# Start-up reordering: warm-up matmuls, an earlier expert-bias path, a split W2 load, later Pool constants and a two-step first rotary product

A Trainium2 kernel in raw Bass, reviewed for correctness before it was run.

## The reference

~~~python
import numpy as np
import jax
import jax.numpy as jnp
def _softmax(x, axis=-1):
    return jax.nn.softmax(x, axis=axis)
def _gelu(x):
    return jax.nn.gelu(x, approximate=True)
def _silu(x):
    return jax.nn.silu(x)
def _sigmoid(x):
    return jax.nn.sigmoid(x)
def _layernorm(x, axis=-1, eps=1e-05):
    m = jnp.mean(x, axis=axis, keepdims=True)
    v = jnp.var(x, axis=axis, keepdims=True)
    return (x - m) / jnp.sqrt(v + eps)
def _scatter_add(tgt, idx, src, axis=0):
    return tgt.at[idx].add(src)
def _segment_sum(src, seg, n):
    return jax.ops.segment_sum(src, seg, n)
kernel_name = 'mk_seq_preln_d1_jaxref_r8_f1b352'
def setup_inputs(seed: int=0):
    np.random.seed(seed)
    _w = jnp.asarray
    def _L0_attn_setup():
        import jax, jax.numpy as jnp
        import numpy as np
        import math
        S = 128
        EPS = 1e-05
        def _rope_seq(x):
            B, L, two, s = x.shape
            half = s // 2
            pos = jnp.arange(L, dtype=jnp.float32)[:, None]
            inv_freq = 10000.0 ** (jnp.arange(half, dtype=jnp.float32) / half)
            sinusoid = pos[..., None] * inv_freq[None, None, :]
            sin = jnp.sin(sinusoid)
            cos = jnp.cos(sinusoid)
            x1, x2 = jnp.split(x, 2, axis=-1)
            return jnp.concatenate([x1 * cos - x2 * sin, x2 * cos + x1 * sin], axis=-1)
        key = jax.random.key(seed)
        ks = jax.random.split(key, 8)
        B, L, D = (8, 128, 128)
        E = 2 * D
        x = jax.random.normal(ks[0], (B, L, D), dtype=jnp.float32)
        g = jnp.ones((1,), dtype=jnp.float32)
        uv_w = jax.random.normal(ks[1], (2 * E + S, D), dtype=jnp.float32) * 0.02
        gamma = jax.random.uniform(ks[2], (2, S), dtype=jnp.float32)
        beta = jax.random.uniform(ks[3], (2, S), dtype=jnp.float32)
        w_rel = jax.random.uniform(ks[4], (2 * L - 1,), dtype=jnp.float32)
        o_w = jax.random.normal(ks[5], (D, E), dtype=jnp.float32) * 0.02
        res_scale = jnp.ones((D,), dtype=jnp.float32)
        return {'x': x, 'g': g, 'uv_w': uv_w, 'gamma': gamma, 'beta': beta, 'w_rel': w_rel, 'o_w': o_w, 'res_scale': res_scale}
    _L0_attn_in = _L0_attn_setup()
    def _L0_ffn_setup():
        import jax, jax.numpy as jnp
        import numpy as np
        B, S, H, F, E, K = (4, 512, 128, 512, 8, 2)
        LN_EPS = 1e-05
        key = jax.random.key(seed)
        kx, kr, k1, k2 = jax.random.split(key, 4)
        x = jax.random.normal(kx, (B, S, H), dtype=jnp.float32)
        gamma = jnp.ones((H,), jnp.float32)
        beta = jnp.zeros((H,), jnp.float32)
        Wr = jax.random.normal(kr, (H, E), jnp.float32) * 0.02
        br = jnp.zeros((E,), jnp.float32)
        W1 = jax.random.normal(k1, (E, H, F), jnp.float32) * (1.0 / np.sqrt(H))
        b1 = jnp.zeros((E, F), jnp.float32)
        W2 = jax.random.normal(k2, (E, F, H), jnp.float32) * (1.0 / np.sqrt(F))
        b2 = jnp.zeros((E, H), jnp.float32)
        return {'x': x, 'gamma': gamma, 'beta': beta, 'Wr': Wr, 'br': br, 'W1': W1, 'b1': b1, 'W2': W2, 'b2': b2}
    _L0_ffn_in = _L0_ffn_setup()
    _d = {'L0_attn_x': _L0_attn_in['x'], 'L0_attn_g': _L0_attn_in['g'], 'L0_attn_uv_w': _L0_attn_in['uv_w'], 'L0_attn_gamma': _L0_attn_in['gamma'], 'L0_attn_beta': _L0_attn_in['beta'], 'L0_attn_w_rel': _L0_attn_in['w_rel'], 'L0_attn_o_w': _L0_attn_in['o_w'], 'L0_attn_res_scale': _L0_attn_in['res_scale'], 'L0_ffn_gamma': _L0_ffn_in['gamma'], 'L0_ffn_beta': _L0_ffn_in['beta'], 'L0_ffn_Wr': _L0_ffn_in['Wr'], 'L0_ffn_br': _L0_ffn_in['br'], 'L0_ffn_W1': _L0_ffn_in['W1'], 'L0_ffn_b1': _L0_ffn_in['b1'], 'L0_ffn_W2': _L0_ffn_in['W2'], 'L0_ffn_b2': _L0_ffn_in['b2']}
    _x0 = _d['L0_attn_x']
    _d['L0_attn_x'] = jax.random.normal(jax.random.fold_in(jax.random.key(seed), 1), (8, 512, 128), dtype=_x0.dtype)
    del _x0
    return _d
def reference(L0_attn_x, L0_attn_g, L0_attn_uv_w, L0_attn_gamma, L0_attn_beta, L0_attn_w_rel, L0_attn_o_w, L0_attn_res_scale, L0_ffn_gamma, L0_ffn_beta, L0_ffn_Wr, L0_ffn_br, L0_ffn_W1, L0_ffn_b1, L0_ffn_W2, L0_ffn_b2):
    def _L0_attn_ref(x, g, uv_w, gamma, beta, w_rel, o_w, res_scale):
        import jax, jax.numpy as jnp
        import numpy as np
        import math
        S = 128
        EPS = 1e-05
        def _rope_seq(x):
            B, L, two, s = x.shape
            half = s // 2
            pos = jnp.arange(L, dtype=jnp.float32)[:, None]
            inv_freq = 10000.0 ** (jnp.arange(half, dtype=jnp.float32) / half)
            sinusoid = pos[..., None] * inv_freq[None, None, :]
            sin = jnp.sin(sinusoid)
            cos = jnp.cos(sinusoid)
            x1, x2 = jnp.split(x, 2, axis=-1)
            return jnp.concatenate([x1 * cos - x2 * sin, x2 * cos + x1 * sin], axis=-1)
        B, L, D = x.shape
        E = (uv_w.shape[0] - S) // 2
        sqrt_s = math.sqrt(S)
        norm = jnp.linalg.norm(x, axis=-1, keepdims=True) * D ** (-0.5)
        xn = x / jnp.maximum(norm, EPS) * g
        uv = jax.nn.silu(xn @ uv_w.T)
        u = uv[..., :E]
        v = uv[..., E:2 * E]
        base = uv[..., 2 * E:]
        base = base[:, :, None, :] * gamma[None, None] + beta
        base = _rope_seq(base)
        q = base[:, :, 0]
        k = base[:, :, 1]
        qk = jnp.einsum('bis,bjs->bij', q, k)
        idx = jnp.arange(L)[None, :] - jnp.arange(L)[:, None] + (L - 1)
        qk = qk + w_rel[idx][None]
        kernel = jnp.square(jax.nn.relu(qk / sqrt_s))
        out = u * jnp.einsum('bij,bje->bie', kernel, v)
        out = out @ o_w.T
        return x * res_scale + out
    def _L0_ffn_ref(x, gamma, beta, Wr, br, W1, b1, W2, b2):
        import jax, jax.numpy as jnp
        import numpy as np
        B, S, H, F, E, K = (4, 512, 128, 512, 8, 2)
        LN_EPS = 1e-05
        residual = x
        mu = jnp.mean(x, axis=-1, keepdims=True)
        var = jnp.var(x, axis=-1, keepdims=True)
        xn = (x - mu) * jax.lax.rsqrt(var + LN_EPS) * gamma + beta
        probs = jax.nn.softmax(xn @ Wr + br, axis=-1)
        scores, idx = jax.lax.top_k(probs, K)
        def expert_fn(w):
            W1_e, b1_e, W2_e, b2_e = w
            return jax.nn.relu(xn @ W1_e + b1_e) @ W2_e + b2_e
        full = jax.lax.map(expert_fn, (W1, b1, W2, b2))
        full = jnp.moveaxis(full, 0, 2)
        c = jnp.einsum('ef,efh->eh', jax.nn.relu(b1), W2) + b2
        c_total = c.sum(axis=0)
        sel_full = jnp.take_along_axis(full, idx[..., None], axis=2)
        c_sel = c[idx]
        output = jnp.sum(scores[..., None] * (sel_full - c_sel + c_total), axis=2)
        return residual + output
    x = L0_attn_x
    x = x + _L0_attn_ref(_layernorm(x, axis=-1), L0_attn_g, L0_attn_uv_w, L0_attn_gamma, L0_attn_beta, L0_attn_w_rel, L0_attn_o_w, L0_attn_res_scale)
    x = x + _L0_ffn_ref(_layernorm(x, axis=-1), L0_ffn_gamma, L0_ffn_beta, L0_ffn_Wr, L0_ffn_br, L0_ffn_W1, L0_ffn_b1, L0_ffn_W2, L0_ffn_b2)
    return x
_drawn_inputs = setup_inputs
def setup_inputs(seed=0):
    import zlib
    import numpy as np
    out = dict(_drawn_inputs(seed))
    spreads = {'L0_attn_res_scale': (1.0, 0.2),
     'L0_ffn_gamma': (1.0, 0.2),
     'L0_ffn_beta': (0.0, 0.1),
     'L0_ffn_br': (0.0, 0.1),
     'L0_ffn_b1': (0.0, 0.1),
     'L0_ffn_b2': (0.0, 0.1)}
    factors = {}
    for name, (base, spread) in spreads.items():
        noise = np.random.default_rng([zlib.crc32(name.encode()), seed]).standard_normal(out[name].shape)
        drawn = base * np.exp(spread * noise) if base else spread * noise
        out[name] = jnp.asarray(drawn.astype(out[name].dtype))
    for name, factor in factors.items():
        out[name] = (out[name] * factor).astype(out[name].dtype)
    return out
~~~

## The kernel before

This version passed the check below.

Parts that the change does not touch are left out, as marked.

~~~python
import concourse.bass as bass
from concourse import mybir
from contextlib import ExitStack
BATCH, L, D, S, E = 8, 512, 128, 128, 256
NE, F, TOPK = 8, 512, 2
P = 128
T = L // P
NT = BATCH * T
ROWS = BATCH * L
REGION = ROWS + P
SLOTS = NE * REGION + P
NSLOT = 16
FIRST, OLD = 5, 6
NA = FIRST * L * TOPK // P - (NE - 1)
NB1 = (OLD * L * TOPK - NA * P + NE * (P - 1)) // P
NB2 = ((OLD + 1) * L * TOPK - NA * P + NE * (P - 1)) // P
LV = 3
NBLK = ROWS * TOPK // P + NE - 1
NB = NBLK - NA
RW = D + 2
NOWHERE = ROWS * TOPK + 808
EPS = 1e-5
POOL_A, POOL0, ROPE, SOFT, TOP, POS = 9, 22, 4, 10, 3, 6
SEG_AT = 8
TABA, TAIL_AT, TABB = 16, 2, 22
HALF = S // 2
PARTS = ((0, 0), (0, 1), (1, 0))
MID_AT, XN_AT, ROUTER_AT, EXP_AT, PREFIX_AT, COUNT_AT = 2, 3, 5, 7, 8, 10
SCATTER_AT, TAILS_AT, ADD_AT, RES_AT = 11, 29, 61, 4
WROW = F + D + T
def build_layer(nc, x, g, uv_w, gamma, beta, w_rel, o_w, res_scale, ffn_gamma, ffn_beta,
                Wr, br, W1, b1, W2, b2, rope_cos, rope_sin, out):
    f32, f32r, u32, i32 = mybir.dt.float32, mybir.dt.float32r, mybir.dt.uint32, mybir.dt.int32
    ALU = mybir.AluOpType
    ACT = mybir.ActivationFunctionType
    AX = mybir.AxisListType.X
    slots = nc.dram_tensor("slots", [SLOTS, RW], f32).ap()
    y2 = nc.dram_tensor("y2", [ROWS * TOPK, D], f32).ap()
    w_long = nc.dram_tensor("w_long", [1, 3 * P], f32).ap()
    NREL = w_rel.shape[1]
    ctx = ExitStack()
    with ctx:
        def sb(name, shape, dt=f32):
            return ctx.enter_context(nc.sbuf_tensor(name, shape, dt))
        def sem(name):
            return ctx.enter_context(nc.semaphore(name))
        def ps(name, shape):
            return ctx.enter_context(nc.psum_tensor(name, shape, f32))
        B_xT, B_m = ps("B_xT", [P, 512]), ps("B_m", [P, 512])
        B_uv, B_S, B_o = ps("B_uv", [P, 1024]), ps("B_S", [P, 2, 512]), ps("B_o", [P, 1024])
        B_T = (B_xT[:, 0:P], B_S[:, 0, 0:P])
        B_h = (B_uv[:, 0:F], B_uv[:, F:2 * F])
        B_y = (B_o[:, 0:D], B_o[:, 512:512 + D])
        ident = sb("ident", [P, P])
        flip = sb("flip", [P, P])
        ones = sb("ones", [P, P])
        before = sb("before", [P, P])
        minus_half = sb("minus_half", [P, 2 * T])
# ... lines 59 to 70 left out
        G = sb("G", [P, 2, 2 * P], f32r)
# ... lines 72 to 74 left out
        g_col = sb("g_col", [P, 1])
        cosT = sb("cosT", [P, L])
        sinT = sb("sinT", [P, L])
        res_rep = sb("res_rep", [P, D])
# ... lines 79 to 82 left out
        W1s = sb("W1s", [P, NE, WROW])
        W2s = sb("W2s", [P, NE * F])
        b1_rows = sb("b1_rows", [NE * T, P])
        b1_min = sb("b1_min", [P, NE * T])
        c_rows = sb("c_rows", [2 * NE + 1, D])
# ... lines 88 to 117 left out
        K = sb("K", [P, T, L])
# ... lines 119 to 181 left out
        s_w_row, s_ld_rope, s_ld_rep, s_ld_w1 = sem("bias_row_filled"), sem("rope_loaded"), sem("rep_loaded"), sem("w1_loaded")
        s_ld_w2, s_ld_b2 = sem("w2_loaded"), sem("b2_loaded")
        s_ld_g, s_ld_affine, s_ld_last = sem("g_loaded"), sem("ffn_affine_loaded"), sem("last_bias_loaded")
        s_pool0 = sem("pool_constants")
        s_wT_ps, s_wT = sem("weights_transposed_psum"), sem("weights_transposed")
        s_b1_ps, s_b1 = sem("b1T_ps"), sem("b1T_step")
        s_c_ps, s_c_rows, s_d_ps, s_d = sem("c_rows_ps"), sem("c_rows_ready"), sem("d_ps"), sem("d_ready")
        x_loaded = sem("x_loaded")
# ... lines 190 to 192 left out
        proj_ps, silu_done = sem("proj_ps"), sem("silu_done")
        scaled, rope_step = sem("base_scaled"), sem("rope_step")
        s_ps, k_step = sem("scores_ps"), sem("k_step")
        av_ps, gated, ow_ps, x1_ready = sem("av_ps"), sem("gated"), sem("ow_ps"), sem("x1_ready")
# ... lines 197 to 222 left out
        def tok(b):
            return bass.ds(b * T, T)
        def apart(eng):
            eng.sem_inc(takes_wait[eng.engine], 1)
        def pipeline(eng):
            def at(t):
                return [b if 0 <= b < BATCH else None for b in (t + 2, t + 1, t, t - 1)] + [t]
            for t in range(1, BATCH):
                yield at(t)
        def loads_of(n):
            return 16 * (n // NSLOT + 1)
        def puts_below(k, end):
            return 16 * len(range(k, end, NSLOT))
        def y2_rows(b):
            return y2[b * L * TOPK:(b + 1) * L * TOPK, :].rearrange("(t p k) d -> p t (k d)", p=P, k=TOPK)
        def out_rows(b):
            return out[b, :, :].rearrange("(t p) d -> p t d", p=P)
        def zero_tails(eng, experts):
            for e in experts:
                row = eng.value_load(tail_pos[0:1, e:e + 1], min_val=0, max_val=SLOTS - 2 * P)
                eng.dma_start(slots[bass.ds(row, P), :], zrow[:, :]).then_inc(tails, 16)
        @block.sync
        def _(sp):
            def load_x(b):
                if b > 0:
                    sp.wait_ge(x_loaded, 16 * b)
                sp.dma_start(x_all[:, b * T:(b + 1) * T, :],
                             x[b, :, :].rearrange("(t p) d -> p t d", p=P)).then_inc(x_loaded, 16)
            load_x(0)
            sp.dma_start(uvw_raw[:, :, :], uv_w.rearrange("(c p) d -> p c d", p=P)).then_inc(s_ld_uvw, 16)
            with nc.allow_non_contiguous_dma(reason="128 words each, once"):
                sp.dma_start(g_col[:, :], g.partition_broadcast(P)).then_inc(s_ld_g, 16)
                sp.dma_start(b1_rows[:, :], b1.rearrange("e (c p) -> (e c) p", p=P)).then_inc(s_ld_b1, 16)
                load_x(1)
                sp.dma_start(cosT[:, :], rope_cos).then_inc(s_ld_rope, 16)
                for lo, hi in ((0, HALF), (HALF, 0)):
                    sp.dma_start(sinT[lo:lo + HALF, :], rope_sin[hi:hi + HALF, :]).then_inc(s_ld_rope, 16)
                sp.dma_start(W2s[:, :].rearrange("p (e c d) -> p e c d", e=NE, c=T),
                             W2.rearrange("e (c p) d -> p e c d", p=P)).then_inc(s_ld_w2, 16)
                for rep, vector in ((res_rep, res_scale), (br_rep, br)):
                    sp.dma_start(rep[:, :], vector.partition_broadcast(P)).then_inc(s_ld_rep, 16)
                load_x(2)
                sp.dma_start(wr_sb[:, :], Wr).then_inc(s_ld_affine, 16)
                sp.dma_start(fg_col[:, :], ffn_gamma.rearrange("(d a) -> d a", a=1)).then_inc(s_ld_affine, 16)
                sp.dma_start(fb_col[:, :], ffn_beta.rearrange("(d a) -> d a", a=1)).then_inc(s_ld_affine, 16)
            sp.dma_start(c_rows[NE + 1:2 * NE + 1, :], b2).then_inc(s_ld_b2, 16)
            sp.dma_start(W1s[:, :, 0:F],
                         W1.rearrange("e h f -> h e f")).then_inc(s_ld_w1, 16)
            for b in range(3, BATCH):
                load_x(b)
            sp.wait_ge(s_pool0, POOL0)
            sp.dma_start(slots[NE * REGION:SLOTS, :], zrow[:, :]).then_inc(dump_zeroed, 16)
            def copy_rows(b):
                sp.wait_ge(xs2_ready, b + 1)
                after(sp, scattered[b % 2], 16 * TOPK * T * (b // 2))
                sp.dma_start(rows[:, b % 2, 1, :, 0:D], rows[:, b % 2, 0, :, 0:D]).then_inc(xn_copied[b % 2], 16)
            for b in range(BATCH - 1):
                copy_rows(b)
            def load_block(n):
                k = n % NSLOT
# ... lines 283 to 332 left out
        def _(pool):
            pool.memset(ones[:, :], 1.0).then_inc(s_pool0, 1)
            pool.memset(ident[:, :], 0.0).then_inc(s_pool0, 1)
            pool.memset(eye8[:, :, :], 0.0).then_inc(s_pool0, 1)
            pool.memset(flip[:, :], 0.0).then_inc(s_pool0, 1)
            pool.memset(minus_half[:, :], -0.5).then_inc(s_pool0, 1)
            pool.wait_ge(s_pool0, 5)
            pool.affine_select(out=ident[:, :], in_=ident[:, :], compare_op=ALU.not_equal, fill=1.0,
                               base=0, pattern=[[-1, P]], channel_multiplier=1).then_inc(s_pool0, 1)
            pool.affine_select(out=before[:, :], in_=ones[:, :], compare_op=ALU.is_gt, fill=0.0,
                               base=0, pattern=[[1, P]], channel_multiplier=-1).then_inc(s_pool0, 1)
            pool.affine_select(out=eye8[:, :, :], in_=eye8[:, :, :], compare_op=ALU.not_equal, fill=1.0,
# ... lines 345 to 347 left out
            def later_constants():
# ... lines 349 to 351 left out
                pool.memset(taken[:, 0:1], 0.0).then_inc(s_pool0, 1)
                pool.iota(iota8[:, :], [[1, NE]], 0, 0, allow_small_or_imprecise_dtypes=True).then_inc(s_pool0, 1)
                pool.iota(region8[:, :], [[REGION, NE]], 0, 0, allow_small_or_imprecise_dtypes=True).then_inc(s_pool0, 1)
                pool.iota(blk_id[:, :], [[1, NBLK]], 0, 0, allow_small_or_imprecise_dtypes=True).then_inc(s_pool0, 1)
                pool.iota(blk128[:, :], [[P, NBLK]], 0, 0, allow_small_or_imprecise_dtypes=True).then_inc(s_pool0, 1)
                pool.iota(dest[:, :, :], [[1, TOPK], [TOPK * P, T]], 0, TOPK,
                          allow_small_or_imprecise_dtypes=True).then_inc(s_pool0, 1)
                pool.wait_ge(s_pool0, POOL_A + 9)
                pool.affine_select(out=upto[:, :, :], in_=upto[:, :, :], compare_op=ALU.is_ge, fill=0.0,
# ... lines 361 to 367 left out
                pool.wait_ge(s_pool0, POOL0)
            def ln1_pow(b):
                pool.wait_ge(ln1_var, b + 1)
                after(pool, z_ready, b)
# ... lines 372 to 377 left out
                                   ALU.mult).then_inc(res_step, 1)
                pool.wait_ge(res_step, 2 * b + 1)
                after(pool, x1_ready, b)
                pool.tensor_tensor(res[:, :, :], z[:, q % 2], x_all[:, tok(b), :], ALU.add).then_inc(res_step, 1)
            def ln2_pow(b):
                pool.wait_ge(ln2_var, b + 1)
                pool.tensor_tensor(rs2[:, :, :], pw2[:, :, :],
                                   minus_half[:, :].rearrange("p (a t) -> p a t", a=2),
                                   ALU.pow).then_inc(ln2_rstd, 1)
            def scatter_tile(b, q, c):
                if c == 0:
                    pool.wait_ge(pos_step, POS * (b + 1))
                    pool.wait_ge(soft_step, SOFT * (b + 1))
                    pool.wait_ge(xn_copied[b % 2], 16 * (b // 2 + 1))
                pool.indirect_dma_start(
                    out=slots, out_offset=bass.IndirectOffsetOnAxis(ap=pos[:, q % 2, c:c + 1], axis=0),
                    in_=rows[:, q % 2, c // T, c % T, :], in_offset=None).then_inc(scattered[b % 2], 16)
            def scatter(b, q):
                for c in range(TOPK * T):
                    scatter_tile(b, q, c)
            ln1_pow(0)
            later_constants()
            ln1_pow(1)
            pool.wait_ge(s_ld_rep, 16 * 2)
            ln1_pow(2)
            residual(0, 0)
            for n, p, a, r, q in pipeline(pool):
                if a is not None and n is not None:
                    residual(a, q)
                if r is not None:
                    ln2_pow(r)
                if n is not None:
                    ln1_pow(n)
                if r is not None and r > 0 and n is not None:
                    scatter(r - 1, q)
                if a == BATCH - 2:
                    residual(a, q)
                    scatter(r - 1, q)
                if a == BATCH - 1:
                    scatter(r - 1, q)
            ln2_pow(BATCH - 1)
            scatter(BATCH - 2, BATCH - 2)
            def put(n):
                k = n % NSLOT
# ... lines 422 to 431 left out
        def _(act):
            act.dma_start(w_row[:, 0:NREL], w_rel).then_inc(s_ld_skew, 16)
            act.dma_start(ow_raw[:, :], o_w).then_inc(s_ld_uvw, 16)
            act.wait_ge(s_pool0, 1)
            nc.scalar.activation(xnT[:, 0:1], ones[:, 0:1], ACT.Silu).then_inc(s_act0, 1)
            act.wait_ge(s_w_row, 1)
            act.dma_start(w_long, w_row[:, :]).then_inc(s_ld_skew, 16)
# ... lines 439 to 442 left out
            act.wait_ge(s_ld_skew, 32)
            act.dma_start(w_skew[:, :], bass.AP(tensor=w_long.tensor, offset=0,
                                                ap=[[1, P], [1, 2 * P]])).then_inc(s_ld_skew, 16)
            def evac_xT(b, q):
# ... lines 447 to 449 left out
            def silu(b, n, q):
                act.wait_ge(proj_ps, 3 * b + n + 1)
                if n == 0:
                    after(act, scaled, 2 * b)
                if n == 1:
                    after(act, gated, b - 1)
# ... lines 456 to 460 left out
            def evac_xnT(b):
                act.wait_ge(xnT_ps, b + 1)
                after(act, logit_ps, b)
                after(act, s_ld_affine, 0 if b else 48)
                nc.scalar.activation(xnT[:, :], B_m[:, :], ACT.Identity, bias=fb_col[:, :],
                                     scale=fg_col[:, :]).then_inc(xnT_ready, 1)
            def exps(b):
# ... lines 468 to 488 left out
            def squares(b, j):
                act.wait_ge(s_ps, 4 * b + j + 1)
                after(act, k_step, 8 * b + 2 * j - 2)
                after(act, s_ld_last, 0 if b else 16)
                nc.scalar.activation(s_rel[:, j % 2, :], B_S[:, j % 2, :], ACT.Relu, bias=w_last[:, :]).then_inc(k_step, 1)
                if j == 0:
                    after(act, av_ps, b)
                act.wait_ge(k_step, 8 * b + 2 * j + 1)
                nc.scalar.activation(K[:, j, :], s_rel[:, j % 2, :], ACT.Square).then_inc(k_step, 1)
            def scale_base(b):
# ... lines 499 to 501 left out
                for k in range(2):
                    nc.scalar.activation(gbase[:, k, :], base2[:, :], ACT.Identity, bias=gb[:, 1, k:k + 1],
                                         scale=gb[:, 0, k:k + 1]).then_inc(scaled, 1)
            def residual_of_ffn(i):
                act.wait_ge(sc2_ready, i // T + 1)
# ... lines 507 to 582 left out
                    weights_of(n + 2)
                if n >= 2:
                    weighted(n - 2)
                if n + 2 < NBLK:
                    block_input(n + 2)
                if n == XN_AT:
                    evac_xnT(BATCH - 1)
                if n % 2 == 0 and RES_AT <= n < RES_AT + 2 * NT:
                    residual_of_ffn((n - RES_AT) // 2)
                if n == EXP_AT:
                    exps(BATCH - 1)
            for k in range(NSLOT):
                act.wait_ge(blk_stored[k], puts_below(k, NBLK))
            for t in (1, 3):
                act.dma_start(fin[BATCH - 1][:, t].rearrange("p k d -> p (k d)"),
                              y2_rows(BATCH - 1)[:, t, :]).then_inc(late_loaded[t], 16)
            for t in (1, 3):
                act.wait_ge(late_step, 2 * t + 2)
                act.dma_start(out_rows(BATCH - 1)[:, t, :], acc[:, (BATCH - 1) * T + t, :]).then_inc(stored, 16)
        @block.tensor
        def _(te):
            te.wait_ge(s_pool0, POOL_A)
            te.wait_ge(s_ld_uvw, 32)
            for c in range(4):
                last = nc.tensor.transpose(B_uv[:, c * P:(c + 1) * P], uvw_raw[:, c, :], ident[:, :])
            nc.tensor.transpose(B_uv[:, 4 * P:5 * P], uvw_raw[:, 4, :], ident[:, :])
            for c in range(2):
                last = nc.tensor.transpose(B_uv[:, 640 + c * P:768 + c * P], ow_raw[:, c * P:(c + 1) * P], ident[:, :])
            last.then_inc(s_wT_ps, 1)
            te.wait_ge(s_ld_b1, 16)
            nc.tensor.transpose(B_m[:, 0:NE * T], b1_rows[:, :], ident[0:NE * T, 0:NE * T]).then_inc(s_b1_ps, 1)
            def bias_window():
                te.wait_ge(s_ld_skew, 48)
                for s in range(2):
                    d = 1 - s
                    last = nc.tensor.matmul(B_o[:, s * P:(s + 1) * P], w_skew[:, d * P:(d + 1) * P], flip[:, :],
                                            start=True, stop=True)
                last.then_inc(s_wT_ps, 1)
            def constant_rows(experts):
                if 0 in experts:
                    te.wait_ge(s_b1, 4)
                    te.wait_ge(s_ld_w2, 16)
                for e in experts:
                    for c in range(T):
                        i = e * T + c
                        last = nc.tensor.matmul(B_m[0:NE + 1, P:2 * P], b1_cols[:, i, :], W2s[:, i * D:(i + 1) * D],
                                                start=(i == 0), stop=(i == NE * T - 1))
                if NE - 1 in experts:
                    last.then_inc(s_c_ps, 1)
            def constants_of(h):
                if h == 0:
                    te.wait_ge(s_c_rows, 1)
                    te.wait_ge(s_pool0, POOL0)
                    te.wait_ge(s_ld_b2, 16)
                after(te, s_d, h)
                for i in range(4):
                    last = nc.tensor.matmul(B_m[:, i * D:(i + 1) * D], own[:, 4 * h + i, :], c_rows[:, :],
                                            start=True, stop=True)
                last.then_inc(s_d_ps, 1)
            def transpose_x(b):
                after(te, silu_done, 3 * b - 2)
                for t in range(T):
                    te.wait_ge(xs_ready, T * b + t + 1)
                    last = nc.tensor.transpose(B_xT[:, t * P:(t + 1) * P], xs[:, t, :], ident[:, :])
                last.then_inc(xT_ps, 1)
            def project_base(b, q):
                te.wait_ge(xT_split, b + 1)
                for k, (w_part, x_part) in enumerate(PARTS):
                    last = nc.tensor.matmul(B_xT[:, :], uvT[:, w_part, 4 * P:5 * P], xT[:, q % 2, x_part, :],
                                            start=(k == 0), stop=(k == len(PARTS) - 1))
                last.then_inc(proj_ps, 1)
            def project_u(b, q):
                after(te, silu_done, 3 * b)
                for c in range(2):
                    for k, (w_part, x_part) in enumerate(PARTS):
                        last = nc.tensor.matmul(B_uv[:, c * 512:(c + 1) * 512], uvT[:, w_part, c * P:(c + 1) * P],
                                                xT[:, q % 2, x_part, :], start=(k == 0), stop=(k == len(PARTS) - 1))
                last.then_inc(proj_ps, 1)
            def project_v(b, q):
                te.wait_ge(silu_done, 3 * b + 2)
                for t in range(T):
                    for k, (x_part, w_part) in enumerate(PARTS):
                        last = nc.tensor.matmul(B_uv[:, t * E:(t + 1) * E], xT[:, q % 2, x_part, t * P:(t + 1) * P],
                                                uvT[:, w_part, E:2 * E], start=(k == 0), stop=(k == len(PARTS) - 1))
                last.then_inc(proj_ps, 1)
            def scores(b):
                te.wait_ge(rope_step, ROPE * (b + 1))
                for j in range(T):
                    if not isinstance(b, int) or 4 * b + j >= 2:
                        te.wait_ge(k_step, 8 * b + 2 * j - 3)
                    varies = (2 - j) * P
                    last = nc.tensor.matmul(B_S[:, j % 2, :], qk[:, 1, j * P:(j + 1) * P], qk[:, 0, :],
                                            start=True, stop=True)
                    if varies > 0:
                        for part in range(2):
                            last = nc.tensor.matmul(B_S[:, j % 2, L - varies:], ident_r[:, :], G[:, part, 0:varies],
                                                    start=False, stop=(part == 1), skip_group_check=True)
                    last.then_inc(s_ps, 1)
            def attend(b, q, tiles):
# ... lines 682 to 684 left out
                for j in tiles:
                    te.wait_ge(k_step, 8 * b + 2 * j + 2)
                    for c in range(2):
                        last = nc.tensor.matmul(B_o[:, c * 512:(c + 1) * 512], v2[:, q % 2, j, c * P:(c + 1) * P],
                                                K[:, j, :], start=(j == 0), stop=(j == T - 1))
                if T - 1 in tiles:
                    last.then_inc(av_ps, 1)
            def output(b):
                te.wait_ge(gated, b + 1)
                for t in range(T):
                    for c in range(2):
                        last = nc.tensor.matmul(B_o[:, t * P:(t + 1) * P], go[:, c, t * P:(t + 1) * P], owT[:, c, :],
                                                start=(c == 0), stop=(c == 1))
                last.then_inc(ow_ps, 1)
            def transpose_xn(b, q):
# ... lines 700 to 703 left out
                for t in range(T):
                    last = nc.tensor.transpose(B_m[:, t * P:(t + 1) * P], rows[:, q % 2, 0, t, 0:D], ident[:, :])
                last.then_inc(xnT_ps, 1)
            def router(b):
                te.wait_ge(xnT_ready, b + 1)
                for t in range(T):
                    last = nc.tensor.matmul(B_m[:, t * NE:(t + 1) * NE], xnT[:, t * P:(t + 1) * P], wr_sb[:, :],
                                            start=True, stop=True)
                last.then_inc(logit_ps, 1)
            def prefix(b):
                te.wait_ge(top_step, TOP * (b + 1))
                nc.tensor.matmul(B_m[:, 0:T * NE], before_r[:, :], sel[:, :, :], start=True, stop=False)
                for t in range(T - 1):
                    nc.tensor.matmul(B_m[:, (t + 1) * NE:T * NE], ones_r[:, :],
                                     sel[:, t, :].unsqueeze(1).broadcast_to([P, T - 1 - t, NE]),
                                     start=False, stop=False, skip_group_check=True)
                last = nc.tensor.matmul(B_m[:, 0:T * NE], ones_r[:, :], selcum[:, :].unsqueeze(1).broadcast_to([P, T, NE]),
                                        start=False, stop=True)
                last.then_inc(prefix_ps, 1)
            def count(i, batches):
                te.wait_ge(pos_step, POS * batches)
                nc.tensor.matmul(B_m[:, 0:NE], ones_r[:, :], selcum[:, :], start=True, stop=True).then_inc(cnt_ps, 1)
            def block_rows(n):
                te.wait_ge(blk_loaded[n % NSLOT], loads_of(n))
# ... lines 728 to 730 left out
                if n == 1:
                    te.wait_ge(k_step, 8 * BATCH - 3)
                nc.tensor.transpose(B_T[n % 2], xb[:, n % NSLOT, 0:D], ident[:, :]).then_inc(xbT_ps, 1)
            def hidden(n):
                te.wait_ge(W1c_ready, n + 1)
                te.wait_ge(xbT_ready, n + 1)
                after(te, h_ready, n - 1)
                for c in range(T):
                    last = nc.tensor.matmul(B_h[n % 2][:, c * P:(c + 1) * P], W1c[n % 4][:, c * P:(c + 1) * P],
                                            xbT[:, n % 2, :], start=True, stop=True)
                last.then_inc(h_ps, 1)
            def expert_out(n):
                w = te.value_load(w_tab[0:1, n:n + 1], min_val=0, max_val=(NE - 1) * F)
                te.wait_ge(h_ready, n + 1)
                after(te, yd_ready, n - 1)
                if n == 0:
                    te.wait_ge(x1_ready, BATCH)
                for c in range(T):
                    last = nc.tensor.matmul(B_y[n % 2], hT[:, n % 2, c * P:(c + 1) * P],
                                            W2s[:, bass.ds(w + c * D, D)], start=(c == 0), stop=(c == T - 1))
                last.then_inc(y_ps, 1)
            transpose_x(0)
            bias_window()
            te.wait_ge(s_wT, 2)
            project_base(0, 0)
            project_u(0, 0)
            constant_rows((0, 1))
            project_v(0, 0)
            constant_rows((2,))
            te.wait_ge(s_wT, 4)
            scores(0)
            transpose_x(1)
            constant_rows((3, 4))
            project_base(1, 1)
            project_u(1, 1)
            constant_rows((5, 6, 7))
            attend(0, 0, (0, 1))
            constants_of(0)
            transpose_x(2)
            attend(0, 0, (2,))
            constants_of(1)
            attend(0, 0, (3,))
            project_v(1, 1)
            project_base(2, 2)
            output(0)
            for n, p, a, r, q in pipeline(te):
                if a == BATCH - 2:
                    count(0, FIRST)
                if a == BATCH - 1:
                    count(1, OLD)
# ... lines 781 to 827 left out
        def _(dve):
            def chain(s, total, b):
                count = [0]
                def link(ins, wait=True):
                    count[0] += 1
                    assert count[0] <= total
                    ins.then_inc(s, 1)
                    if wait:
                        dve.wait_ge(s, total * b + count[0])
                return link
            tt, ts, stt = nc.vector.tensor_tensor, nc.vector.tensor_scalar, nc.vector.scalar_tensor_tensor
            cp, red = nc.vector.tensor_copy, nc.vector.tensor_reduce
            def scan_constants():
                dve.wait_ge(s_pool0, POOL_A)
                cp(ones_r[:, :], ones[:, :])
                cp(before_r[:, :], before[:, :])
                ts(selcum[:, :], ones[:, 0:NE], 0.0, None, ALU.mult).then_inc(s_dve0, 1)
            def bias_row():
                dve.wait_ge(s_ld_skew, 16)
                cp(w_row[:, NREL:], w_row[:, NREL - 1:NREL].broadcast_to([1, 3 * P - NREL])).then_inc(s_w_row, 1)
            def weights_high():
                dve.wait_ge(s_wT_ps, 1)
                cp(uvT[:, 0, :], B_uv[:, 0:640]).then_inc(s_wT, 1)
            def weights_low():
                dve.wait_ge(s_wT, 1)
                tt(uvT[:, 1, :], B_uv[:, 0:640], uvT[:, 0, :].bitcast(f32), ALU.subtract)
                cp(owT[:, :, :], B_uv[:, 640:896].rearrange("p (c d) -> p c d", c=2)).then_inc(s_wT, 1)
            def expert_bias():
                dve.wait_ge(s_b1_ps, 1)
                ts(d_b1[:, :, D:D + T], B_m[:, 0:NE * T].rearrange("p (e c) -> p e c", e=NE), -1.0, None,
                   ALU.mult).then_inc(s_b1, 1)
                ts(b1_min[:, :], B_m[:, 0:NE * T], 0.0, None, ALU.min).then_inc(s_b1, 1)
                ts(b1_cols[:, :, NE:NE + 1].rearrange("p i m -> p (i m)"), B_m[:, 0:NE * T], 0.0, None,
                   ALU.max).then_inc(s_b1, 1)
                dve.wait_ge(s_b1, 2)
# ... lines 863 to 866 left out
            def bias_window():
                dve.wait_ge(s_wT_ps, 2)
                cp(ident_r[:, :], ident[:, :])
                dve.wait_ge(s_ld_last, 16)
                ts(G[:, 0, :], B_o[:, 0:2 * P], w_last[:, :], None, ALU.subtract).then_inc(s_wT, 1)
# ... lines 872 to 879 left out
                link(last)
                apart(dve)
                for t in range(T):
                    last = nc.vector.bn_aggr(mv1[:, t, :], st1[:, t, :])
                link(last)
                ts(pw1[:, 0, :], mv1[:, :, 1], EPS, None, ALU.add)
                link(ts(c1[:, :], mv1[:, :, 1], EPS * EPS, EPS ** 3, ALU.mult, ALU.add))
                tt(pw1[:, 1, :], mv1[:, :, 1], c1[:, :], ALU.max).then_inc(ln1_var, 1)
            def ln1_apply(b):
                dve.wait_ge(ln1_rstd, b + 1)
                after(dve, z_ready, b)
                stt(mr1[:, :], mv1[:, :, 0], -1.0, rs1[:, 0, :], ALU.mult, ALU.mult).then_inc(mr1_ready, 1)
                after(dve, xs_ready, T * b)
                ts(rg[:, :], rs1[:, 1, :], g_col[:, :], None, ALU.mult).then_inc(rg_ready, 1)
                dve.wait_ge(rg_ready, 2 * b + 1)
                stt(mrg[:, :], mv1[:, :, 0], -1.0, rg[:, :], ALU.mult, ALU.mult).then_inc(rg_ready, 1)
            def xT_rest(b, q):
                dve.wait_ge(xT_ready, b + 1)
                tt(xT[:, q % 2, 1, :], B_xT[:, :], xT[:, q % 2, 0, :].bitcast(f32), ALU.subtract).then_inc(xT_split, 1)
            both = [P, 2, L]
            def rope_cos(b):
                dve.wait_ge(s_ld_rope, 48)
                dve.wait_ge(scaled, 2 * b + 2)
                after(dve, rope_step, ROPE * b)
                tt(t1[:, :, :], gbase[:, :, :], cosT[:, :].unsqueeze(1).broadcast_to(both),
                   ALU.mult).then_inc(rope_step, 1)
            def rope_sin(b):
                after(dve, rope_step, ROPE * b)
                dve.wait_ge(scaled, 2 * b + 2)
                for lo, hi in ((0, HALF), (HALF, 0)):
                    tt(t2[lo:lo + HALF, :, :], gbase[hi:hi + HALF, :, :],
                       sinT[hi:hi + HALF, :].unsqueeze(1).broadcast_to([HALF, 2, L]), ALU.mult).then_inc(rope_step, 1)
            def rope_sum(b):
                dve.wait_ge(rope_step, ROPE * b + 3)
                after(dve, s_ps, 4 * b)
                tt(qk[:, :, :], t1[:, :, :], t2[:, :, :], ALU.add).then_inc(rope_step, 1)
            def gate(b, q):
                dve.wait_ge(av_ps, b + 1)
                after(dve, ow_ps, b)
                tt(go[:, :, :], B_o[:, :].rearrange("p (c l) -> p c l", c=2),
                   u2[:, q % 2, :].rearrange("p (c l) -> p c l", c=2), ALU.mult).then_inc(gated, 1)
            def ln2_stats(b):
                link = chain(ln2_step, 2, b)
# ... lines 923 to 946 left out
            def logits(b):
                link = chain(soft_step, SOFT, b)
                dve.wait_ge(logit_ps, b + 1)
                link(tt(lg[:, :, 0:NE], B_m[:, 0:T * NE].rearrange("p (t e) -> p t e", t=T),
                        br_rep[:, :].unsqueeze(1).broadcast_to([P, T, NE]), ALU.add))
                for t in range(T):
# ... lines 953 to 958 left out
                link(last)
                return link
            def softmax(b, q, link):
                dve.wait_ge(exp_done, b + 1)
# ... lines 963 to 1051 left out
            def table_b():
                count = [0]
                def tab(ins):
                    count[0] += 1
                    ins.then_inc(tabB_step, 1)
                    dve.wait_ge(tabB_step, count[0])
                    return count[0]
                pns = [P, NB, LV * NE]
                dve.wait_ge(cnt_ps, 4)
                tab(cp(cnt[:, :], B_m[:, 0:NE]))
                assert tab(tt(tail_pos[:, :], cnt[:, :], region8[:, :], ALU.add)) == TAIL_AT
                tab(ts(cnt_i[:, 0, :], cnt[:, :], float(P - 1), None, ALU.add))
# ... lines 1064 to 1092 left out
                after(dve, y_ps, n - 1)
                if n == 0:
                    dve.wait_ge(av_ps, BATCH)
                tt(hT[:, n % 2, :].rearrange("p (c r) -> p c r", c=T), B_h[n % 2].rearrange("p (c r) -> p c r", c=T),
                   W1c[n % 4][:, F + D:F + D + T].unsqueeze(2).broadcast_to([P, T, P]), ALU.max).then_inc(h_ready, 1)
            def expert_sum(n):
                dve.wait_ge(y_ps, n + 1)
                after(dve, y_ready, n - 1)
                tt(yd[:, n % 2, :], B_y[n % 2], W1c[n % 4][:, F:F + D], ALU.add).then_inc(yd_ready, 1)
            def add_choice(i):
                b, k = i // TOPK, i % TOPK
                a = acc[:, b * T:(b + 1) * T, :]
                if k == 0:
                    dve.wait_ge(acc_ready, T * (b + 1))
                    dve.wait_ge(fin_loaded[b], 16)
                else:
                    dve.wait_ge(fin_step, i)
                tt(a, a, fin[b][:, :, k, :], ALU.add).then_inc(fin_step, 1)
            bias_row()
            ln1_stats(0)
            scan_constants()
            weights_high()
            dve.wait_ge(s_ld_g, 16)
            ln1_apply(0)
            weights_low()
            expert_bias()
            xT_rest(0, 0)
            bias_window()
            ln1_stats(1)
            rope_cos(0)
            rope_sin(0)
            ln1_apply(1)
            rope_sum(0)
            ln1_stats(2)
            xT_rest(1, 1)
            ln1_apply(2)
            rope_cos(1)
            dve.wait_ge(s_c_ps, 1)
            cp(c_rows[0:NE + 1, :], B_m[0:NE + 1, P:2 * P]).then_inc(s_c_rows, 1)
            rope_sin(1)
            rope_sum(1)
            xT_rest(2, 2)
            gate(0, 0)
            ln2_stats(0)
            dve.wait_ge(s_dve0, 1)
            dve.wait_ge(s_pool0, POOL0)
            dve.wait_ge(s_ld_rep, 16 * 2)
# ... lines 1140 to 1208 left out
_INS = ["L0_attn_x", "L0_attn_g", "L0_attn_uv_w", "L0_attn_gamma", "L0_attn_beta", "L0_attn_w_rel",
# ... lines 1210 to 1217 left out
def kernel(**inputs):
# ... lines 1219 to 1225 left out
    args = [nc.dram_tensor(name, a.shape, mybir.dt.from_np(a.dtype), kind="ExternalInput").ap()
            for name, a in arrays.items()]
    out = nc.dram_tensor("out", (BATCH, L, D), mybir.dt.float32, kind="ExternalOutput").ap()
# ... lines 1229 to 1232 left out
~~~

## The change

The change shortens the prologue before the first batch reaches steady state. TensorE runs twelve throwaway matmuls to warm its clock, the b1 transpose moves ahead of the weight transposes, and expert 0's constant rows move ahead of the first x transposes. To feed them early, W2 is loaded in two pieces, experts 0–1 first and the other six after the rotary tables. GpSimd defers its later constants until batch 0's rotary step is done, and the first cosine product starts on each half of the scaled base as soon as that half exists.

~~~diff
--- before.py
+++ after.py
@@ -21,8 +21,9 @@
 NOWHERE = ROWS * TOPK + 808
 EPS = 1e-5
 POOL_A, POOL0, ROPE, SOFT, TOP, POS = 9, 22, 4, 10, 3, 6
 SEG_AT = 8
+WARM = 12
 TABA, TAIL_AT, TABB = 16, 2, 22
 HALF = S // 2
 PARTS = ((0, 0), (0, 1), (1, 0))
 MID_AT, XN_AT, ROUTER_AT, EXP_AT, PREFIX_AT, COUNT_AT = 2, 3, 5, 7, 8, 10
@@ -250,16 +251,19 @@
                              x[b, :, :].rearrange("(t p) d -> p t d", p=P)).then_inc(x_loaded, 16)
             load_x(0)
             sp.dma_start(uvw_raw[:, :, :], uv_w.rearrange("(c p) d -> p c d", p=P)).then_inc(s_ld_uvw, 16)
             with nc.allow_non_contiguous_dma(reason="128 words each, once"):
+                sp.dma_start(b1_rows[:, :], b1.rearrange("e (c p) -> (e c) p", p=P)).then_inc(s_ld_b1, 16)
                 sp.dma_start(g_col[:, :], g.partition_broadcast(P)).then_inc(s_ld_g, 16)
-                sp.dma_start(b1_rows[:, :], b1.rearrange("e (c p) -> (e c) p", p=P)).then_inc(s_ld_b1, 16)
+                def load_W2(lo, hi):
+                    sp.dma_start(W2s[:, lo * F:hi * F].rearrange("p (e c d) -> p e c d", e=hi - lo, c=T),
+                                 W2[lo:hi].rearrange("e (c p) d -> p e c d", p=P)).then_inc(s_ld_w2, 16)
+                load_W2(0, 2)
                 load_x(1)
                 sp.dma_start(cosT[:, :], rope_cos).then_inc(s_ld_rope, 16)
                 for lo, hi in ((0, HALF), (HALF, 0)):
                     sp.dma_start(sinT[lo:lo + HALF, :], rope_sin[hi:hi + HALF, :]).then_inc(s_ld_rope, 16)
-                sp.dma_start(W2s[:, :].rearrange("p (e c d) -> p e c d", e=NE, c=T),
-                             W2.rearrange("e (c p) d -> p e c d", p=P)).then_inc(s_ld_w2, 16)
+                load_W2(2, NE)
                 for rep, vector in ((res_rep, res_scale), (br_rep, br)):
                     sp.dma_start(rep[:, :], vector.partition_broadcast(P)).then_inc(s_ld_rep, 16)
                 load_x(2)
                 sp.dma_start(wr_sb[:, :], Wr).then_inc(s_ld_affine, 16)
@@ -395,10 +399,11 @@
             def scatter(b, q):
                 for c in range(TOPK * T):
                     scatter_tile(b, q, c)
             ln1_pow(0)
+            ln1_pow(1)
+            pool.wait_ge(rope_step, ROPE)
             later_constants()
-            ln1_pow(1)
             pool.wait_ge(s_ld_rep, 16 * 2)
             ln1_pow(2)
             residual(0, 0)
             for n, p, a, r, q in pipeline(pool):
@@ -600,18 +605,21 @@
                 act.wait_ge(late_step, 2 * t + 2)
                 act.dma_start(out_rows(BATCH - 1)[:, t, :], acc[:, (BATCH - 1) * T + t, :]).then_inc(stored, 16)
         @block.tensor
         def _(te):
+            te.wait_ge(s_pool0, 1)
+            for i in range(WARM):
+                nc.tensor.matmul(B_S[:, 0, 0:P], ones[:, :], ones[:, :], start=True, stop=True)
             te.wait_ge(s_pool0, POOL_A)
+            te.wait_ge(s_ld_b1, 16)
+            nc.tensor.transpose(B_m[:, 0:NE * T], b1_rows[:, :], ident[0:NE * T, 0:NE * T]).then_inc(s_b1_ps, 1)
             te.wait_ge(s_ld_uvw, 32)
             for c in range(4):
                 last = nc.tensor.transpose(B_uv[:, c * P:(c + 1) * P], uvw_raw[:, c, :], ident[:, :])
             nc.tensor.transpose(B_uv[:, 4 * P:5 * P], uvw_raw[:, 4, :], ident[:, :])
             for c in range(2):
                 last = nc.tensor.transpose(B_uv[:, 640 + c * P:768 + c * P], ow_raw[:, c * P:(c + 1) * P], ident[:, :])
             last.then_inc(s_wT_ps, 1)
-            te.wait_ge(s_ld_b1, 16)
-            nc.tensor.transpose(B_m[:, 0:NE * T], b1_rows[:, :], ident[0:NE * T, 0:NE * T]).then_inc(s_b1_ps, 1)
             def bias_window():
                 te.wait_ge(s_ld_skew, 48)
                 for s in range(2):
                     d = 1 - s
@@ -621,8 +629,10 @@
             def constant_rows(experts):
                 if 0 in experts:
                     te.wait_ge(s_b1, 4)
                     te.wait_ge(s_ld_w2, 16)
+                if 2 in experts:
+                    te.wait_ge(s_ld_w2, 32)
                 for e in experts:
                     for c in range(T):
                         i = e * T + c
                         last = nc.tensor.matmul(B_m[0:NE + 1, P:2 * P], b1_cols[:, i, :], W2s[:, i * D:(i + 1) * D],
@@ -748,16 +758,17 @@
                 for c in range(T):
                     last = nc.tensor.matmul(B_y[n % 2], hT[:, n % 2, c * P:(c + 1) * P],
                                             W2s[:, bass.ds(w + c * D, D)], start=(c == 0), stop=(c == T - 1))
                 last.then_inc(y_ps, 1)
+            constant_rows((0,))
             transpose_x(0)
             bias_window()
             te.wait_ge(s_wT, 2)
             project_base(0, 0)
             project_u(0, 0)
-            constant_rows((0, 1))
+            constant_rows((1,))
+            constant_rows((2,))
             project_v(0, 0)
-            constant_rows((2,))
             te.wait_ge(s_wT, 4)
             scores(0)
             transpose_x(1)
             constant_rows((3, 4))
@@ -897,9 +908,15 @@
                 dve.wait_ge(xT_ready, b + 1)
                 tt(xT[:, q % 2, 1, :], B_xT[:, :], xT[:, q % 2, 0, :].bitcast(f32), ALU.subtract).then_inc(xT_split, 1)
             both = [P, 2, L]
             def rope_cos(b):
-                dve.wait_ge(s_ld_rope, 48)
+                if b == 0:
+                    dve.wait_ge(s_ld_rope, 48)
+                    for k in range(2):
+                        dve.wait_ge(scaled, k + 1)
+                        last = tt(t1[:, k, :], gbase[:, k, :], cosT[:, :], ALU.mult)
+                    last.then_inc(rope_step, 1)
+                    return
                 dve.wait_ge(scaled, 2 * b + 2)
                 after(dve, rope_step, ROPE * b)
                 tt(t1[:, :, :], gbase[:, :, :], cosT[:, :].unsqueeze(1).broadcast_to(both),
                    ALU.mult).then_inc(rope_step, 1)
@@ -1110,13 +1127,13 @@
                 tt(a, a, fin[b][:, :, k, :], ALU.add).then_inc(fin_step, 1)
             bias_row()
             ln1_stats(0)
             scan_constants()
-            weights_high()
+            expert_bias()
             dve.wait_ge(s_ld_g, 16)
             ln1_apply(0)
+            weights_high()
             weights_low()
-            expert_bias()
             xT_rest(0, 0)
             bias_window()
             ln1_stats(1)
             rope_cos(0)
~~~

## The check

The check is the build for the chip, then a run in the instruction-level simulator with its race detector on. The run must end, and the outputs must be finite and agree with the reference within bounds. The ways it can end:

A. it passes
B. a data race: two accesses to the same memory (SBUF, PSUM or DRAM) that nothing orders, a PSUM bank conflict among them
C. a semaphore race: a wait that different increments can meet, or an increment or clear that is not ordered with a wait and can change what the wait sees
D. deadlock or hang: instructions wait on each other for ever, whether the build finds the cycle, the simulator stops, or the run times out
E. NaN or inf turns up in an output or on the way
F. wrong values: finite, but they differ from the reference by more than the check allows
G. a read of memory that was never written or still holds another tile's data, or an access out of bounds
H. the build refuses the kernel: no space, an operand or instruction that the hardware rules do not allow, or a check of the builder such as low-precision accumulation
I. the chip stops the program with an error

## The review, before the run

**Order on VectorE and TensorE.** TensorE now waits `s_ld_b1`, transposes b1 into `B_m` and raises `s_b1_ps`. It then does the weight transposes and enters `constant_rows((0,))`, which waits `s_b1` at 4. VectorE reaches `expert_bias()` after `bias_row`, `ln1_stats(0)` and `scan_constants`. In the lines shown, none of these needs a TensorE result later than `s_b1_ps`. `weights_high` follows `ln1_apply(0)`, and TensorE waits `s_wT` at 2 only after `bias_window`. No cycle.

**Pool deferral.** `pool.wait_ge(rope_step, ROPE)` needs cosine 1 + sine 2 + sum 1 = 4. `rope_sum(0)` sits behind `ln1_apply(1)`, which needs `ln1_pow(1)`, and that call now precedes the wait. The visible `POOL0` waits on TensorE and VectorE come after batch 0's rotary step. SP's comes after its x loads, which need nothing from Pool. No cycle found.

**`B_m`.** The constant-row group opens at i = 0 and closes at i = 31 in columns P:2P. Between its pieces TensorE writes only `B_xT`, `B_o`, `B_uv` and `B_S`. The b1 columns have been read before it opens, because of `s_b1` at 4. Safe.

**Warm-up.** `ones` is ready at `s_pool0` ≥ 1, the same wait ScalarE already uses. `B_S[:, 0, 0:P]` has no reader before `scores(0)` overwrites it with `start=True`. Safe.

**`rope_cos(0)`.** Product k waits `scaled` ≥ k+1, and ScalarE raises `scaled` in order. Only the second product increments `rope_step`. One engine's later increment covering its earlier instruction is already relied on in `weights_low`. `t1` has no earlier reader. Shapes are [P, L] throughout. Safe.

**W2 addresses.** Experts 0 and 1 use `W2s` columns 0:1024, the first piece. Expert 2 onward waits 32. `expert_out` runs after that wait on the same engine. The slices and rearranges match.

**`s_ld_w2`: least trusted.** Before, one DMA raised it by 16 and one wait asked for 16. Now `load_W2(0, 2)` and `load_W2(2, NE)` each raise the same semaphore by 16, to a total of 32.

TensorE waits for the intermediate value: `te.wait_ge(s_ld_w2, 16)`. It then reads `W2s[:, 0:512]` for expert 0.

What separates the two loads on SP is `load_x(1)`, whose wait is `x_loaded` ≥ 16. That is the load of x batch 0, not of W2. The rotary loads add no wait. SP can therefore issue the second piece while the first is still in flight, and nothing makes SP wait for TensorE to pass 16.

Sharing the SP queue does not order completion. The Trainium skill's page "DMA: Bandwidth & Descriptors" says the engines post their +1 increments independently. It adds that two in-flight DMAs sharing a semaphore can satisfy an intermediate wait before the earlier one has landed. For example, 10 increments from the first piece and 6 from the second meet 16, and expert 0's rows may then be incomplete. If each DMA is counted as one +16, either one can meet the wait.

The rest of the kernel avoids this pattern. `load_x` holds each load behind `sp.wait_ge(x_loaded, 16 * b)` on this same queue. `s_ld_rope`, `s_ld_rep` and `s_ld_affine` are waited on only at their totals of 48, 32 and 48. `s_ld_skew`'s intermediate values are separated by waits before each later DMA. The fin, late and block transfers each have their own semaphore. The 32 wait for expert 2 is sound; the 16 wait is not.

The simulated transfer order may well give correct numbers. The race detector should still object to a wait that two unordered increments can meet. The unordered read of `W2s` is the same fault seen as a data race. A second semaphore for the later piece, or an SP wait of `s_ld_w2` ≥ 16 before issuing it, would close the hole.

Chances: A 13, B 7, C 73, D 3, E 0.5, F 1, G 1, H 1, I 0.5.

Forecast: C

## The result

The version failed with a semaphore race.

~~~text
SemaphoreRace: PE (I-4039) waits for semaphore $110 w2_loaded >= 16, which can be met by SP (I-56) (incremented it to 16) and also by SP (I-62) (incremented it to 32): on hardware the wait may pass after either.
~~~

## The repair

A later version passed the same check. Against the failing version:

~~~diff
--- before.py
+++ after.py
@@ -175,19 +175,19 @@
         yd = sb("yd", [P, 2, D])
         yb = u2[:, :, :].rearrange("p q l -> p (q l)").rearrange("p (n d) -> p n d", n=NSLOT)
         fin = [x_all[:, b * T * TOPK:(b + 1) * T * TOPK, :].rearrange("p (t k) d -> p t k d", k=TOPK) for b in range(4)]
         fin += [w.rearrange("p k l -> p (k l)").rearrange("p (t k d) -> p t k d", t=T, k=TOPK)
                 for w in (gbase[:, :, :], th_v[:, :].rearrange("p (k l) -> p k l", k=2))]
         fin += [v2[:, q, :, :].rearrange("p t (k d) -> p t k d", k=TOPK) for q in range(2)]
         s_dve0, s_act0 = sem("setup_dve_step"), sem("table_loaded")
         s_ld_uvw, s_ld_b1, s_ld_small, s_ld_skew = sem("uvw_loaded"), sem("b1_loaded"), sem("small_loaded"), sem("skew_loaded")
         s_w_row, s_ld_rope, s_ld_rep, s_ld_w1 = sem("bias_row_filled"), sem("rope_loaded"), sem("rep_loaded"), sem("w1_loaded")
-        s_ld_w2, s_ld_b2 = sem("w2_loaded"), sem("b2_loaded")
+        s_ld_w2_first, s_ld_w2, s_ld_b2 = sem("w2_first_loaded"), sem("w2_loaded"), sem("b2_loaded")
         s_ld_g, s_ld_affine, s_ld_last = sem("g_loaded"), sem("ffn_affine_loaded"), sem("last_bias_loaded")
         s_pool0 = sem("pool_constants")
         s_wT_ps, s_wT = sem("weights_transposed_psum"), sem("weights_transposed")
         s_b1_ps, s_b1 = sem("b1T_ps"), sem("b1T_step")
         s_c_ps, s_c_rows, s_d_ps, s_d = sem("c_rows_ps"), sem("c_rows_ready"), sem("d_ps"), sem("d_ready")
         x_loaded = sem("x_loaded")
         ln1_step, ln1_var, ln1_rstd = sem("ln1_step"), sem("ln1_var"), sem("ln1_rstd")
         mr1_ready, rg_ready, xs_ready, z_ready, res_step = sem("mr1_ready"), sem("rg_ready"), sem("xs_ready"), sem("z_ready"), sem("res_step")
         xT_ps, xT_ready, xT_split = sem("xT_ps"), sem("xT_ready"), sem("xT_split")
@@ -248,27 +248,27 @@
                 if b > 0:
                     sp.wait_ge(x_loaded, 16 * b)
                 sp.dma_start(x_all[:, b * T:(b + 1) * T, :],
                              x[b, :, :].rearrange("(t p) d -> p t d", p=P)).then_inc(x_loaded, 16)
             load_x(0)
             sp.dma_start(uvw_raw[:, :, :], uv_w.rearrange("(c p) d -> p c d", p=P)).then_inc(s_ld_uvw, 16)
             with nc.allow_non_contiguous_dma(reason="128 words each, once"):
                 sp.dma_start(b1_rows[:, :], b1.rearrange("e (c p) -> (e c) p", p=P)).then_inc(s_ld_b1, 16)
                 sp.dma_start(g_col[:, :], g.partition_broadcast(P)).then_inc(s_ld_g, 16)
-                def load_W2(lo, hi):
+                def load_W2(lo, hi, loaded):
                     sp.dma_start(W2s[:, lo * F:hi * F].rearrange("p (e c d) -> p e c d", e=hi - lo, c=T),
-                                 W2[lo:hi].rearrange("e (c p) d -> p e c d", p=P)).then_inc(s_ld_w2, 16)
-                load_W2(0, 2)
+                                 W2[lo:hi].rearrange("e (c p) d -> p e c d", p=P)).then_inc(loaded, 16)
+                load_W2(0, 2, s_ld_w2_first)
                 load_x(1)
                 sp.dma_start(cosT[:, :], rope_cos).then_inc(s_ld_rope, 16)
                 for lo, hi in ((0, HALF), (HALF, 0)):
                     sp.dma_start(sinT[lo:lo + HALF, :], rope_sin[hi:hi + HALF, :]).then_inc(s_ld_rope, 16)
-                load_W2(2, NE)
+                load_W2(2, NE, s_ld_w2)
                 for rep, vector in ((res_rep, res_scale), (br_rep, br)):
                     sp.dma_start(rep[:, :], vector.partition_broadcast(P)).then_inc(s_ld_rep, 16)
                 load_x(2)
                 sp.dma_start(wr_sb[:, :], Wr).then_inc(s_ld_affine, 16)
                 sp.dma_start(fg_col[:, :], ffn_gamma.rearrange("(d a) -> d a", a=1)).then_inc(s_ld_affine, 16)
                 sp.dma_start(fb_col[:, :], ffn_beta.rearrange("(d a) -> d a", a=1)).then_inc(s_ld_affine, 16)
             sp.dma_start(c_rows[NE + 1:2 * NE + 1, :], b2).then_inc(s_ld_b2, 16)
             sp.dma_start(W1s[:, :, 0:F],
                          W1.rearrange("e h f -> h e f")).then_inc(s_ld_w1, 16)
@@ -623,21 +623,21 @@
                 te.wait_ge(s_ld_skew, 48)
                 for s in range(2):
                     d = 1 - s
                     last = nc.tensor.matmul(B_o[:, s * P:(s + 1) * P], w_skew[:, d * P:(d + 1) * P], flip[:, :],
                                             start=True, stop=True)
                 last.then_inc(s_wT_ps, 1)
             def constant_rows(experts):
                 if 0 in experts:
                     te.wait_ge(s_b1, 4)
+                    te.wait_ge(s_ld_w2_first, 16)
+                if 2 in experts:
                     te.wait_ge(s_ld_w2, 16)
-                if 2 in experts:
-                    te.wait_ge(s_ld_w2, 32)
                 for e in experts:
                     for c in range(T):
                         i = e * T + c
                         last = nc.tensor.matmul(B_m[0:NE + 1, P:2 * P], b1_cols[:, i, :], W2s[:, i * D:(i + 1) * D],
                                                 start=(i == 0), stop=(i == NE * T - 1))
                 if NE - 1 in experts:
                     last.then_inc(s_c_ps, 1)
             def constants_of(h):
                 if h == 0:
~~~

## Which parts matter

Each of these was run through the same check:

- only the part of the repair at lines 184 to 184 (from `s_ld_w2, s_ld_b2 = sem("w2_loaded"), sem("b2_loaded")`) of the failing version: failed with a semaphore race, as before
- the repair without its part at lines 632 to 634 (from `te.wait_ge(s_ld_w2, 16)`) of the failing version: failed with a data race ("RaceCondition: Single-core race (core 0) / READ(W2s) without proper synchronization with prior op WRITE(W2s) that updates w2_first_loaded to 16, but this READ only waited on w2_first_loaded >= 0. The prior op is SDMA packets on HWDGE queue of SP (qSPDynamicHW) engines 0,1,2,3,4,5,6,7,8,9,10,11,12,13,14,15 (#4 on engine 0). / Prior Instruction I-56 :  SP DMACopy out=[dt.float32@W2s_set:[[4096, 128], [128, 8], [1, 128]]] in=[dt.float32@L0_ffn_W2_set:[[128, 128], [16384, 8], [1, 128]]] queue=qSPDynamicHW mode=Copy oob_is_err=True cce_op=AluOpType.bypass sin")

## Why

**The fault.** Before the change, one DMA loaded all of `W2s` and raised `s_ld_w2` by 16, so `te.wait_ge(s_ld_w2, 16)` asked for its total. The change splits that load into `load_W2(0, 2)` and `load_W2(2, NE)`. Both end in `.then_inc(s_ld_w2, 16)`, so the total becomes 32. TensorE still waits for 16 before expert 0, and for 32 before expert 2. The value 16 is now an intermediate value of a semaphore with two writers.

**Why two increments can meet it.** On SP, the code between the two pieces is `load_x(1)`, the `cosT` load and two `sinT` loads. The only wait among them is in `load_x`: `sp.wait_ge(x_loaded, 16 * b)`, here 16. It concerns x of batch 0 and says nothing about `W2s`. SP also does not wait for TensorE to pass 16. The second piece can therefore be in flight while the first is unfinished.

Nothing orders the second increment after the wait, and no wait holds the second load until the first is complete. In the simulated run the first load took the semaphore to 16 and the second took it to 32. The detector names both as able to satisfy `w2_loaded >= 16`. I-56 is the piece for experts 0 and 1: the partial run prints its destination as 8 blocks of 128 columns, which is 2 experts times `T = 4`. I-62 is then the other piece, since only two DMAs raise this semaphore.

The Trainium skill, in "DMA: Bandwidth & Descriptors", states the mechanism. Engines post their increments one by one, so early completions of a later DMA can fill up the count of an earlier one on a shared semaphore.

**What the repair does.** It has three connected parts:

- `s_ld_w2_first` is declared.
- `load_W2` takes the semaphore as an argument, and the first piece raises the new one.
- TensorE waits `te.wait_ge(s_ld_w2_first, 16)` before expert 0 and `te.wait_ge(s_ld_w2, 16)` before expert 2.

Each semaphore then has one DMA, and each wait asks for that DMA's whole count. This is a cure: the wait cannot be met until its own piece has landed.

**What the partial runs show.** The declaration alone fails as before, because both loads still raise `s_ld_w2`. The repair without its wait lines fails with a data race. The first piece then raises `w2_first_loaded`, nothing waits on it, and a read of `W2s` is unordered with I-56. Separate semaphores on the load side therefore need the matching waits. By the code, that variant would also leave the old wait for 32 on a semaphore that reaches only 16. The race was reported and a hang was not, so that consequence was not seen.

**What has nothing to do with it.** The warm-up matmuls, the earlier b1 transpose, the swapped `g_col` and `b1_rows` loads, the deferred `later_constants()`, the two-step `rope_cos(0)` and the reordered constant rows all remain in the version that passed.

**Not settled.** No run shows whether the failing version would have given right numbers in the simulator. Two other fixes follow from the code: holding the second load behind `sp.wait_ge(s_ld_w2, 16)`, or making expert 0 wait for 32. The second would lose the early start. Both are not run.

## On a chip

It could do harm: expert 0's constant rows could be computed from `W2s` bytes that have not landed, giving wrong values with no error. The Trainium skill's "DMA: Bandwidth & Descriptors" reports stale reads from this pattern on trn2, but its rule that an engine's increment lands after that engine's earlier writes means one engine must finish its share of the second piece before another finishes the first. No chip run is shown, so how often that happens here is unknown.

## The review in hindsight

The forecast and the cause were right. The deciding step was to list what separates the two loads on SP and ask what each wait covers: `load_x(1)` waits on `x_loaded`, "not of W2". With the total now 32 and a wait left at 16, the tool's message follows directly. The review also suggested "a second semaphore for the later piece", which is in substance the repair that passed.

One supporting remark was loose. The review said the block transfers "each have their own semaphore". The code has `blk_loaded[n % NSLOT]` with `loads_of(n)`, so a slot's semaphore serves several blocks and is waited on at intermediate multiples of 16. That is sound only if a slot's next load is held until the slot's previous load has completed, and the loading code is partly left out above. The passing runs show that the check accepts it, but the reason given was not the right one.

## What to carry to other kernels

When one DMA is split so that part of its data can be used early, count the semaphore again: a wait that used to ask for the total now asks for an intermediate value. Unless the second DMA is held back until the first has completed, give each piece its own semaphore and wait for that semaphore's full 16. Change the loads and the waits together, since in this kernel a new semaphore that no reader waited on turned the semaphore race into a data race. For bytes that an earlier DMA writes, issue order on one queue is not a substitute for a completion wait.
